# A change to a kernel

A Trainium2 kernel in Tile. Each change is traced through the code before it is run; then its result is given, and at the end why.

## The reference

~~~python
import numpy as np
import jax
import jax.numpy as jnp
def _softmax(x, axis=-1):
    return jax.nn.softmax(x, axis=axis)
def _gelu(x):
    return jax.nn.gelu(x, approximate=True)
def _silu(x):
    return jax.nn.silu(x)
def _sigmoid(x):
    return jax.nn.sigmoid(x)
def _layernorm(x, axis=-1, eps=1e-05):
    m = jnp.mean(x, axis=axis, keepdims=True)
    v = jnp.var(x, axis=axis, keepdims=True)
    return (x - m) / jnp.sqrt(v + eps)
def _scatter_add(tgt, idx, src, axis=0):
    return tgt.at[idx].add(src)
def _segment_sum(src, seg, n):
    return jax.ops.segment_sum(src, seg, n)
kernel_name = 'mk_sandwich_d1_jaxref_r4_343e3b'
def setup_inputs(seed: int=0):
    np.random.seed(seed)
    _w = jnp.asarray
    def _L0_attn_setup():
        import jax, jax.numpy as jnp
        import numpy as np
        H = 16
        G = 4
        THETA = 10000.0
        def _rope(x, cos, sin):
            x0 = x[..., ::2]
            x1 = x[..., 1::2]
            r0 = x0 * cos - x1 * sin
            r1 = x0 * sin + x1 * cos
            return jnp.stack([r0, r1], axis=-1).reshape(x.shape)
        key = jax.random.key(seed)
        ks = jax.random.split(key, 5)
        B, S, D = (2, 512, 256)
        return {'x': jax.random.normal(ks[0], (B, S, D), jnp.float32), 'Wq': jax.random.normal(ks[1], (D, D), jnp.float32) * 0.02, 'Wk': jax.random.normal(ks[2], (D, D // G), jnp.float32) * 0.02, 'Wv': jax.random.normal(ks[3], (D, D // G), jnp.float32) * 0.02, 'Wo': jax.random.normal(ks[4], (D, D), jnp.float32) * 0.02}
    _L0_attn_in = _L0_attn_setup()
    def _L0_ffn_setup():
        import jax, jax.numpy as jnp
        import numpy as np
        THRESH_FACTOR = 0.7
        def ternary_quantize(w):
            delta = THRESH_FACTOR * jnp.mean(jnp.abs(w))
            return jnp.where(w > delta, 1.0, jnp.where(w < -delta, -1.0, 0.0)).astype(w.dtype)
        key = jax.random.key(seed)
        k1, k2, k3 = jax.random.split(key, 3)
        B, S, D_IN, D_OUT = (8, 1024, 256, 256)
        inp = {'input': jax.random.normal(k1, (B, S, D_IN), dtype=jnp.float32), 'weight': jax.random.normal(k2, (D_OUT, D_IN), dtype=jnp.float32) * (1.0 / np.sqrt(D_IN)), 'alpha': jnp.ones((1,), dtype=jnp.float32), 'bias': jax.random.normal(k3, (D_OUT,), dtype=jnp.float32) * (1.0 / np.sqrt(D_IN))}
        return inp
    _L0_ffn_in = _L0_ffn_setup()
    _d = {'L0_attn_x': _L0_attn_in['x'], 'L0_attn_Wq': _L0_attn_in['Wq'], 'L0_attn_Wk': _L0_attn_in['Wk'], 'L0_attn_Wv': _L0_attn_in['Wv'], 'L0_attn_Wo': _L0_attn_in['Wo'], 'L0_ffn_weight': _L0_ffn_in['weight'], 'L0_ffn_alpha': _L0_ffn_in['alpha'], 'L0_ffn_bias': _L0_ffn_in['bias']}
    _x0 = _d['L0_attn_x']
    _d['L0_attn_x'] = jax.random.normal(jax.random.fold_in(jax.random.key(seed), 1), (8, 1024, 256), dtype=_x0.dtype)
    del _x0
    return _d
def reference(L0_attn_x, L0_attn_Wq, L0_attn_Wk, L0_attn_Wv, L0_attn_Wo, L0_ffn_weight, L0_ffn_alpha, L0_ffn_bias):
    def _L0_attn_ref(x, Wq, Wk, Wv, Wo):
        import jax, jax.numpy as jnp
        import numpy as np
        H = 16
        G = 4
        THETA = 10000.0
        def _rope(x, cos, sin):
            x0 = x[..., ::2]
            x1 = x[..., 1::2]
            r0 = x0 * cos - x1 * sin
            r1 = x0 * sin + x1 * cos
            return jnp.stack([r0, r1], axis=-1).reshape(x.shape)
        B, S, D = x.shape
        hd = D // H
        Hkv = H // G
        q = x @ Wq
        k = x @ Wk
        v = x @ Wv
        k = jnp.repeat(k.reshape(B, S, Hkv, hd), G, axis=2)
        v = jnp.repeat(v.reshape(B, S, Hkv, hd), G, axis=2)
        inv = 1.0 / THETA ** (jnp.arange(0, D, 2, dtype=jnp.float32) / D)
        ang = jnp.arange(S, dtype=jnp.float32)[:, None] * inv[None, :]
        q = _rope(q, jnp.cos(ang)[None], jnp.sin(ang)[None])
        angk = ang[:, :hd // 2]
        k = _rope(k, jnp.cos(angk)[None, :, None, :], jnp.sin(angk)[None, :, None, :])
        q = q.reshape(B, S, H, hd).transpose(0, 2, 1, 3)
        k = k.transpose(0, 2, 1, 3)
        v = v.transpose(0, 2, 1, 3)
        scores = jnp.einsum('bhqd,bhkd->bhqk', q, k) / jnp.sqrt(jnp.float32(D))
        p = jax.nn.softmax(scores, axis=-1)
        o = jnp.einsum('bhqk,bhkd->bhqd', p, v)
        o = o.transpose(0, 2, 1, 3).reshape(B, S, D)
        return o @ Wo
    def _L0_ffn_ref(input, weight, alpha, bias):
        import jax, jax.numpy as jnp
        import numpy as np
        THRESH_FACTOR = 0.7
        def ternary_quantize(w):
            delta = THRESH_FACTOR * jnp.mean(jnp.abs(w))
            return jnp.where(w > delta, 1.0, jnp.where(w < -delta, -1.0, 0.0)).astype(w.dtype)
        w_ternary = ternary_quantize(weight)
        w_eff = w_ternary * alpha
        out = jnp.einsum('bsd,od->bso', input, w_eff) + bias
        return out
    x = L0_attn_x
    x = x + _layernorm(_L0_attn_ref(_layernorm(x, axis=-1), L0_attn_Wq, L0_attn_Wk, L0_attn_Wv, L0_attn_Wo), axis=-1)
    x = x + _layernorm(_L0_ffn_ref(_layernorm(x, axis=-1), L0_ffn_weight, L0_ffn_alpha, L0_ffn_bias), axis=-1)
    return x
_drawn_inputs = setup_inputs
def setup_inputs(seed=0):
    import zlib
    import numpy as np
    out = dict(_drawn_inputs(seed))
    spreads = {}
    factors = {'L0_attn_Wq': 3.738, 'L0_attn_Wk': 3.697, 'L0_ffn_bias': 8.0}
    for name, (base, spread) in spreads.items():
        noise = np.random.default_rng([zlib.crc32(name.encode()), seed]).standard_normal(out[name].shape)
        drawn = base * np.exp(spread * noise) if base else spread * noise
        out[name] = jnp.asarray(drawn.astype(out[name].dtype))
    for name, factor in factors.items():
        out[name] = (out[name] * factor).astype(out[name].dtype)
    return out
~~~

## The kernel

This version passes the check below.

~~~python
from contextlib import ExitStack
import concourse.bass as bass
import concourse.tile as tile
from concourse import mybir
from concourse.masks import make_identity
from concourse._compat import with_exitstack
F32 = mybir.dt.float32
F32R = mybir.dt.float32r
AF = mybir.ActivationFunctionType
ALU = mybir.AluOpType
AX = mybir.AxisListType
PSUM = bass.MemoryType.PSUM
DRAM = bass.MemoryType.DRAM
P = 128
H = 16
HKV = 4
G = H // HKV
HD = 16
UT = 4
UQ = UT * P
EPS = 1e-5
THRESH_FACTOR = 0.7
@with_exitstack
def kernel_body(
    ctx: ExitStack,
    tc: tile.TileContext,
    x: bass.AP,
    w_q: bass.AP,
    w_k: bass.AP,
    w_v: bass.AP,
    w_o: bass.AP,
    ffn_w: bass.AP,
    alpha: bass.AP,
    bias: bass.AP,
    cos: bass.AP,
    sin: bass.AP,
    out: bass.AP,
):
    nc = tc.nc
    B, S, D = x.shape
    DK = HKV * HD
    ROT = D + DK
    QKV = ROT + DK
    ND = D // P
    NK = S // P
    UPB = S // UQ
    NU = B * UPB
    const = ctx.enter_context(tc.tile_pool(name="const", bufs=1))
    xp = ctx.enter_context(tc.tile_pool(name="xp", bufs=2))
    small = ctx.enter_context(tc.tile_pool(name="small", bufs=4))
    work = ctx.enter_context(tc.tile_pool(name="work", bufs=2))
    qkp = ctx.enter_context(tc.tile_pool(name="qkp", bufs=1))
    qsp = ctx.enter_context(tc.tile_pool(name="qsp", bufs=2))
    ep = ctx.enter_context(tc.tile_pool(name="ep", bufs=5))
    avp = ctx.enter_context(tc.tile_pool(name="avp", bufs=6))
    tailp = ctx.enter_context(tc.tile_pool(name="tailp", bufs=1))
    dram = ctx.enter_context(tc.tile_pool(name="dram", bufs=3, space=DRAM))
    ps_sc = ctx.enter_context(tc.tile_pool(name="ps_sc", bufs=3, space=PSUM))
    ps_av = ctx.enter_context(tc.tile_pool(name="ps_av", bufs=1, space=PSUM))
    ps_m = ctx.enter_context(tc.tile_pool(name="ps_m", bufs=1, space=PSUM))
    def load_x(u, tag, bufs):
        b, half = divmod(u, UPB)
        t = xp.tile([P, UT, D], F32, tag=tag, name=f"{tag}_{u}", bufs=bufs)
        nc.sync.dma_start(
            out=t, in_=x[b, half * UQ : (half + 1) * UQ, :].rearrange("(t p) d -> p t d", p=P)
        )
        return t
    x_sb = {0: load_x(0, "x", 2)}
    ident = const.tile([P, P], F32, name="ident")
    make_identity(nc, ident)
    ident_r = const.tile([P, P], F32R, name="ident_r")
    nc.vector.tensor_copy(ident_r, ident)
    wqkv = const.tile([P, ND, QKV], F32, name="wqkv")
    for src, lo, n in ((w_q, 0, D), (w_k, D, DK), (w_v, ROT, DK)):
        nc.scalar.dma_start(
            out=wqkv[:, :, lo : lo + n], in_=src.rearrange("(c p) n -> p c n", p=P)
        )
    cos_sb = const.tile([P, NK, ROT // 2], F32, name="cos_sb")
    sin_sb = const.tile([P, NK, ROT], F32, name="sin_sb")
    for half in range(UPB):
        ts = slice(half * UT, (half + 1) * UT)
        nc.sync.dma_start(out=cos_sb[:, ts, :], in_=cos[:, ts, :])
        nc.sync.dma_start(out=sin_sb[:, ts, :], in_=sin[:, ts, :])
        if half == 0:
            x_sb[1] = load_x(1, "x", 2)
    wo_sb = const.tile([P, ND, D], F32, name="wo_sb")
    nc.scalar.dma_start(out=wo_sb, in_=w_o.rearrange("(c p) n -> p c n", p=P))
    bias_bc = const.tile([P, D], F32, name="bias_bc")
    nc.scalar.dma_start(out=bias_bc, in_=bias.partition_broadcast(P))
    alpha_bc = const.tile([P, 1], F32, name="alpha_bc")
    nc.scalar.dma_start(out=alpha_bc, in_=alpha.partition_broadcast(P))
    mhalf = const.tile([P, UT], F32, name="mhalf")
    nc.gpsimd.memset(mhalf, -0.5)
    k_st, v_aug = [], []
    for i in range(3):
        k_st.append(const.tile([P, 2, S], F32R, name=f"k_st{i}"))
        v_aug.append(const.tile([P, NK, HKV, 32], F32, name=f"v_aug{i}"))
    def fill_constant_parts(i):
        for a in range(2):
            nc.gpsimd.memset(k_st[i][64 * a + 32 : 64 * a + 64].bitcast(F32), -1.0)
        nc.gpsimd.memset(v_aug[i], 1.0)
    spare = [True]
    def psum(shape, name, dtype=F32):
        if spare[0]:
            return ps_sc.tile(shape, dtype, tag="sc", name=name)
        return ps_m.tile(shape, dtype, tag="m", name=name)
    wt = const.tile([P, ND, D], F32R, name="wt")
    def prepare_ffn_weight():
        ones = work.tile([P, P], F32, tag="xn", name="ones")
        nc.gpsimd.memset(ones, 1.0)
        fw = tailp.tile([P, ND, D], F32, tag="a", name="fw")
        nc.scalar.dma_start(out=fw, in_=ffn_w.rearrange("(c p) d -> p c d", p=P))
        part = small.tile([P, 1], F32, tag="part", name="part")
        nc.vector.tensor_reduce(part, fw, AX.XY, ALU.add, apply_absolute_value=True)
        tot = psum([P, 1], "tot")
        nc.tensor.matmul(tot, ones, part, start=True, stop=True)
        delta = small.tile([P, 2], F32, tag="delta", name="delta")
        nc.vector.tensor_scalar(
            delta[:, 0:1], tot, 1.0 / (D * D), THRESH_FACTOR, ALU.mult, ALU.mult
        )
        nc.vector.tensor_scalar(delta[:, 1:2], delta[:, 0:1], -1.0, None, ALU.mult)
        up = tailp.tile([P, ND, D], F32, tag="xn2", name="up")
        down = tailp.tile([P, ND, D], F32, tag="x1", name="down")
        nc.vector.tensor_scalar(up, fw, delta[:, 0:1], None, ALU.is_gt)
        nc.vector.tensor_scalar(down, fw, delta[:, 1:2], None, ALU.is_lt)
        nc.vector.tensor_tensor(up, up, down, ALU.subtract)
        pt = psum([P, ND, D], "pt_w")
        for oc in range(ND):
            for dc in range(ND):
                nc.tensor.transpose(
                    pt[:, dc, oc * P : (oc + 1) * P], up[:, oc, dc * P : (dc + 1) * P], ident
                )
        nc.vector.tensor_copy(wt, pt)
    def ln_stats(mv, src, t):
        st = small.tile([P, 6], F32, tag="bnst", name="bnst")
        nc.vector.bn_stats(st, src)
        nc.vector.bn_aggr(mv[:, t, :], st)
    def ln_scales(mv):
        sc = small.tile([P, 2, UT], F32, tag="lnsc", name="lnsc")
        nc.gpsimd.tensor_scalar(sc[:, 0, :], mv[:, :, 0], -1.0, 0.0, ALU.mult, ALU.add)
        ve = small.tile([P, UT], F32, tag="lnve", name="lnve")
        nc.gpsimd.tensor_scalar(ve, mv[:, :, 1], EPS, 1.0, ALU.add, ALU.mult)
        nc.gpsimd.tensor_tensor(sc[:, 1, :], ve, mhalf, ALU.pow)
        return sc
    def ln_apply(dst, src, sc, t):
        nc.gpsimd.tensor_scalar(
            dst, src, sc[:, 0, t : t + 1], sc[:, 1, t : t + 1], ALU.add, ALU.mult
        )
    def new_mv(name):
        return small.tile([P, UT, 2], F32, tag="mv", name=name)
    def transposed(src, tag, name, split=False):
        pt = psum([P, 2, ND, P], f"pt_{name}")
        for t in range(2):
            for c in range(ND):
                nc.tensor.transpose(pt[:, t, c, :], src[:, t, c * P : (c + 1) * P], ident)
        if not split:
            dst = work.tile([P, 2, ND, P], F32, tag=tag, name=name)
            nc.scalar.copy(dst, pt)
            return dst
        hi = work.tile([P, 2, ND, P], F32R, tag=tag + "h", name=name + "h")
        lo = work.tile([P, 2, ND, P], F32R, tag=tag + "l", name=name + "l")
        nc.scalar.copy(hi, pt)
        nc.vector.tensor_tensor(lo, pt, hi.bitcast(F32), ALU.subtract)
        return hi, lo
    q_st, dq = {}, {}
    class Project:
        def __init__(self, u):
            self.u = u
            self.b, self.half = divmod(u, UPB)
            self.xt = {}
            mv = new_mv(f"mv0_{u}")
            for t in range(UT):
                ln_stats(mv, x_sb[u][:, t, :], t)
            self.sc = ln_scales(mv)
            self.rot = qkp.tile([P, UT, ROT], F32, tag="rot", name=f"rot_{u}")
            self.hi = qkp.tile([P, 3, UQ], F32R, tag="hi", name=f"hi_{u}")
            self.lo = qkp.tile([P, 3, UQ], F32R, tag="lo", name=f"lo_{u}")
        def x(self, p):
            u = self.u
            xn = work.tile([P, 2, D], F32, tag="xn", name=f"xn_{u}_{p}")
            for t in range(2):
                ln_apply(xn[:, t, :], x_sb[u][:, 2 * p + t, :], self.sc, 2 * p + t)
            self.xt[p] = transposed(xn, "xt", f"xt_{u}_{p}")
        def p(self, t):
            u, ts, xt = self.u, self.half * UT + t, self.xt[t // 2]
            pq = psum([P, QKV], f"pq_{u}_{t}")
            for c in range(ND):
                nc.tensor.matmul(
                    pq, xt[:, t % 2, c, :], wqkv[:, c, :], start=(c == 0), stop=(c == ND - 1)
                )
            t1 = work.tile([P, ROT], F32, tag="t1", name=f"t1_{u}_{t}")
            t2 = work.tile([P, ROT], F32, tag="t2", name=f"t2_{u}_{t}")
            nc.vector.tensor_tensor(
                t1.rearrange("p (i e) -> p i e", e=2),
                pq[:, :ROT].rearrange("p (i e) -> p i e", e=2),
                cos_sb[:, ts, :].unsqueeze(2).to_broadcast([P, ROT // 2, 2]),
                ALU.mult,
            )
            nc.vector.tensor_tensor(
                t2[:, 0::2], pq[:, 1:ROT:2], sin_sb[:, ts, 0::2], ALU.mult
            )
            nc.vector.tensor_tensor(
                t2[:, 1::2], pq[:, 0:ROT:2], sin_sb[:, ts, 1::2], ALU.mult
            )
            nc.scalar.copy(
                v_aug[self.b % 3][:, ts, :, 0:HD],
                pq[:, ROT:].rearrange("p (r d) -> p r d", d=HD),
            )
            nc.gpsimd.tensor_tensor(self.rot[:, t, :], t1, t2, ALU.add)
        def q(self, p):
            u = self.u
            tok = slice(2 * p * P, 2 * (p + 1) * P)
            pt = psum([P, ND, 2, P], f"ptq_{u}_{p}")
            for c in range(ND):
                for t in range(2):
                    nc.tensor.transpose(
                        pt[:, c, t, :], self.rot[:, 2 * p + t, c * P : (c + 1) * P], ident
                    )
            qt = work.tile([P, ND, 2 * P], F32, tag="qt", name=f"qt_{u}_{p}")
            nc.scalar.copy(qt, pt.rearrange("p c t k -> p c (t k)"))
            hi, lo = self.hi[:, 0:ND, tok], self.lo[:, 0:ND, tok]
            nc.gpsimd.tensor_scalar(hi, qt, 1.0, 0.0, ALU.mult, ALU.add)
            nc.gpsimd.tensor_tensor(lo, qt, hi.bitcast(F32), ALU.subtract)
        def k(self):
            u = self.u
            pt = psum([DK, UQ], f"ptk_{u}")
            for t in range(UT):
                nc.tensor.transpose(pt[:, t * P : (t + 1) * P], self.rot[:, t, D:ROT], ident)
            qt = work.tile([P, UQ], F32, tag="qt", name=f"kt_{u}")
            nc.scalar.copy(qt[:DK], pt)
            hi, lo = self.hi[:DK, ND, :], self.lo[:DK, ND, :]
            nc.gpsimd.tensor_scalar(hi, qt[:DK], 1.0, 0.0, ALU.mult, ALU.add)
            nc.gpsimd.tensor_tensor(lo, qt[:DK], hi.bitcast(F32), ALU.subtract)
            dk, dq[u] = [], []
            for i, part in enumerate((self.hi, self.lo)):
                dk.append(dram.tile([DK, UQ], F32, tag=f"dk{i}", name=f"dk{i}_{u}"))
                nc.sync.dma_start(out=dk[i], in_=part[0:DK, ND, :].bitcast(F32))
                dq[u].append(dram.tile([P, ND, UQ], F32, tag=f"dq{i}", name=f"dq{i}_{u}"))
                nc.sync.dma_start(out=dq[u][i], in_=part[:, 0:ND, :].bitcast(F32))
            keys = slice(self.half * UQ, (self.half + 1) * UQ)
            for band, i in enumerate((0, 1, 0)):
                for a in range(2):
                    rows = slice(64 * a + HD * band, 64 * a + HD * band + HD)
                    nc.sync.dma_start(
                        out=k_st[self.b % 3][rows, :, keys].bitcast(F32),
                        in_=dk[i].rearrange("(r a d) t -> a d r t", a=2, d=HD)[a],
                    )
    def stack_queries(u):
        q_st[u] = qsp.tile([P, G, 2, UQ], F32R, tag="qs", name=f"qs_{u}")
        for band, i in enumerate((0, 0, 1)):
            for a in range(2):
                rows = slice(64 * a + HD * band, 64 * a + HD * band + HD)
                nc.sync.dma_start(
                    out=q_st[u][rows].bitcast(F32),
                    in_=dq[u][i][64 * a : 64 * a + 64].rearrange("(j d) c t -> d j c t", d=HD),
                )
    mx = {}
    NROW = 3 * HD
    def max_half(n, r2):
        i, m = divmod(n, NK)
        u, j = divmod(i, G)
        ch, t = divmod(m, UT)
        ks = k_st[(u // UPB) % 3]
        if m == 0 and r2 == 0:
            mx[i] = small.tile([P, 2, UT, 2, 2], F32, tag="mx", name=f"mx_{i}")
        sc = ps_sc.tile([P, 2, 512], F32, tag="sc", name=f"sm_{i}_{m}_{r2}")
        for a in range(2):
            rows = slice(64 * a, 64 * a + NROW)
            nc.tensor.matmul(
                sc[:, a, :],
                q_st[u][rows, j, r2, t * P : (t + 1) * P],
                ks[rows, r2, ch * 512 : (ch + 1) * 512],
                start=True,
                stop=True,
            )
        nc.vector.tensor_reduce(mx[i][:, ch, t, :, r2], sc, AX.X, ALU.max)
    mhl = {}
    def shift_split(i):
        m = mx.pop(i)
        mc = small.tile([P, UT, 2, 2], F32, tag="mc", name=f"mc_{i}")
        nc.vector.tensor_tensor(mc, m[:, 0], m[:, 1], ALU.max)
        hl = mhl[i] = small.tile([P, UT, 2, 2, 2], F32R, tag="mhl", name=f"mhl_{i}")
        nc.vector.tensor_copy(hl[:, :, :, 0, :], mc)
        nc.vector.tensor_tensor(
            hl[:, :, :, 1, :], mc, hl[:, :, :, 0, :].bitcast(F32), ALU.subtract
        )
    def shift_rows(i):
        u, j = divmod(i, G)
        hl = mhl.pop(i)
        pm = psum([8, UQ], f"pm_{i}", F32R)
        for t in range(UT):
            nc.tensor.transpose(
                pm[:, t * P : (t + 1) * P],
                hl[:, t].rearrange("p a l r -> p (a l r)"),
                ident_r,
            )
        mh = work.tile([8, UQ], F32, tag="mh", name=f"mh_{i}")
        nc.scalar.copy(mh, pm.bitcast(F32))
        for a in range(2):
            for l in range(2):
                row, src = 64 * a + NROW + l, 4 * a + 2 * l
                nc.sync.dma_start(
                    out=q_st[u][row : row + 1, j, :, :].bitcast(F32), in_=mh[src : src + 2, :]
                )
    es, av_ps, av_sb = {}, {}, {}
    def exp_half(n, r2):
        i, kt = divmod(n, NK)
        u, j = divmod(i, G)
        ks = k_st[(u // UPB) % 3]
        sc = ps_sc.tile([P, 2, 512], F32, tag="sc", name=f"se_{i}_{kt}_{r2}")
        for a in range(2):
            rows = slice(64 * a, 64 * a + NROW + 2)
            nc.tensor.matmul(
                sc[:, a, :],
                ks[rows, r2, kt * P : (kt + 1) * P],
                q_st[u][rows, j, r2, :],
                start=True,
                stop=True,
            )
        e = es[n, r2] = ep.tile([P, 2, 512], F32, tag="e", name=f"e_{i}_{kt}_{r2}")
        nc.scalar.activation(e, sc, AF.Exp, scale=1.0 / D**0.5)
    def av_step(n):
        i, kt = divmod(n, NK)
        u, j = divmod(i, G)
        va = v_aug[(u // UPB) % 3]
        if kt == 0:
            av_ps[0] = ps_av.tile([P, UQ], F32, tag="av", name=f"av_{i}")
        e = [es.pop((n, r2)) for r2 in range(2)]
        for r in (1, 2, 3, 0):
            nc.tensor.matmul(
                av_ps[0][32 * r : 32 * r + 32, :],
                va[:, kt, r, :],
                e[r // 2][:, r % 2, :],
                start=(kt == 0),
                stop=(kt == NK - 1),
            )
        if kt == NK - 1:
            a = avp.tile([P, UQ], F32, tag="avsb", name=f"avsb_{i}")
            nc.scalar.copy(a, av_ps[0])
            av_sb[u, j] = a
    class Tail:
        def __init__(self, u):
            self.u = u
            self.xr = load_x(u, "xr", 1)
            self.a = tailp.tile([P, UT, D], F32, tag="a", name=f"a_{u}")
            self.mv = new_mv(f"mv1_{u}")
            self.on, self.ot, self.xs = {}, {}, {}
        def n(self, t):
            u = self.u
            pt = psum([P, G, HKV, 32], f"po_{u}_{t}")
            for j in range(G):
                nc.tensor.transpose(
                    pt[:, j].rearrange("p r d -> p (r d)"),
                    av_sb[u, j][:, t * P : (t + 1) * P],
                    ident,
                )
            rec = small.tile([P, G, HKV], F32, tag="rec", name=f"rec_{u}_{t}")
            nc.vector.reciprocal(rec, pt[:, :, :, HD])
            if t % 2 == 0:
                self.on[t // 2] = work.tile([P, 2, D], F32, tag="on", name=f"on_{u}_{t}")
            nc.vector.tensor_tensor(
                self.on[t // 2][:, t % 2, :].rearrange("p (r j d) -> p j r d", r=HKV, d=HD),
                pt[:, :, :, 0:HD],
                rec.unsqueeze(3).to_broadcast([P, G, HKV, HD]),
                ALU.mult,
            )
        def o(self, p):
            self.ot[p] = transposed(self.on[p], "ot", f"ot_{self.u}_{p}")
        def w(self, p):
            pa = psum([P, 2, D], f"pa_{self.u}_{p}")
            for t in range(2):
                for c in range(ND):
                    nc.tensor.matmul(
                        pa[:, t, :],
                        self.ot[p][:, t, c, :],
                        wo_sb[:, c, :],
                        start=(c == 0),
                        stop=(c == ND - 1),
                    )
            nc.scalar.copy(self.a[:, 2 * p : 2 * p + 2, :], pa)
            for t in range(2 * p, 2 * p + 2):
                ln_stats(self.mv, self.a[:, t, :], t)
            if p == 1:
                self.middle()
        def middle(self):
            u, a = self.u, self.a
            sc = ln_scales(self.mv)
            x1 = self.x1 = tailp.tile([P, UT, D], F32, tag="x1", name=f"x1_{u}")
            mv = new_mv(f"mv2_{u}")
            for t in range(UT):
                ln_apply(a[:, t, :], a[:, t, :], sc, t)
                nc.gpsimd.tensor_tensor(x1[:, t, :], a[:, t, :], self.xr[:, t, :], ALU.add)
                ln_stats(mv, x1[:, t, :], t)
            sc = ln_scales(mv)
            self.xn2 = tailp.tile([P, UT, D], F32, tag="xn2", name=f"xn2_{u}")
            for t in range(UT):
                ln_apply(self.xn2[:, t, :], x1[:, t, :], sc, t)
            self.ff = tailp.tile([P, UT, D], F32, tag="a", name=f"f_{u}")
            self.mv = new_mv(f"mv3_{u}")
        def x(self, p):
            self.xs[p] = transposed(
                self.xn2[:, 2 * p : 2 * p + 2, :], "xt2", f"xt2_{self.u}_{p}", split=True
            )
        def f(self, p):
            pf = psum([P, 2, D], f"pf_{self.u}_{p}")
            for t in range(2):
                for i in range(2 * ND):
                    nc.tensor.matmul(
                        pf[:, t, :],
                        self.xs[p][i // ND][:, t, i % ND, :],
                        wt[:, i % ND, :],
                        start=(i == 0),
                        stop=(i == 2 * ND - 1),
                    )
            f = self.ff[:, 2 * p : 2 * p + 2, :]
            nc.vector.scalar_tensor_tensor(
                f, pf, alpha_bc, bias_bc.unsqueeze(1).to_broadcast([P, 2, D]), ALU.mult, ALU.add
            )
            for t in range(2 * p, 2 * p + 2):
                ln_stats(self.mv, self.ff[:, t, :], t)
            if p == 1:
                self.end()
        def end(self):
            b, half = divmod(self.u, UPB)
            sc = ln_scales(self.mv)
            for t in range(UT):
                ln_apply(self.ff[:, t, :], self.ff[:, t, :], sc, t)
                nc.gpsimd.tensor_tensor(
                    self.x1[:, t, :], self.x1[:, t, :], self.ff[:, t, :], ALU.add
                )
            nc.sync.dma_start(
                out=out[b, half * UQ : (half + 1) * UQ, :].rearrange("(t p) d -> p t d", p=P),
                in_=self.x1,
            )
    LEAD = 12
    SPU = G * NK
    NSTEP = NU * SPU
    todo = {}
    def at(step, f, *args):
        todo.setdefault(max(step, -LEAD), []).append((f, args))
    projects, tails = {}, {}
    def begin_project(u):
        projects[u] = Project(u)
    def begin_tail(u):
        tails[u] = Tail(u)
    def part(of, u, name, *args):
        getattr(of[u], name)(*args)
    def load(u):
        x_sb[u] = load_x(u, "x", 2)
    P_PARTS = (("x", 0), ("x", 1), ("p", 0), ("p", 1), ("q", 0), ("p", 2), ("p", 3), ("q", 1), ("k",))
    T_PARTS = (
        (0, "n", 0), (2, "n", 1), (3, "o", 0), (5, "n", 2), (6, "w", 0), (8, "n", 3),
        (9, "o", 1), (11, "w", 1), (18, "x", 0), (20, "x", 1), (22, "f", 0), (24, "f", 1),
    )
    for u in range(2, NU):
        start = SPU * u - LEAD - 4 - 2 * SPU
        at(start - 8, load, u)
        at(start - 1, begin_project, u)
        for k, (name, *args) in enumerate(P_PARTS):
            at(start + 1 + (k * SPU) // len(P_PARTS), part, projects, u, name, *args)
        at(SPU * (u - 1) + 1, stack_queries, u)
    for u in range(NU - 1):
        start = SPU * (u + 1) + 2
        at(start - 1, begin_tail, u)
        for k, name, *args in T_PARTS:
            at(start + k, part, tails, u, name, *args)
    with tc.manual_schedule(engines={mybir.EngineType.PE}):
        begin_project(0)
        fill_constant_parts(0)
        begin_project(1)
        for u in range(2):
            for name, *args in P_PARTS:
                part(projects, u, name, *args)
            stack_queries(u)
        prepare_ffn_weight()
        fill_constant_parts(1)
        fill_constant_parts(2)
        spare[0] = False
        for n in range(-LEAD, NSTEP + 1):
            for r2 in range(2):
                if 0 <= n < NSTEP:
                    exp_half(n, r2)
                if n + LEAD < NSTEP:
                    max_half(n + LEAD, r2)
                if r2 == 0 and n > 0:
                    av_step(n - 1)
            if n + LEAD < NSTEP and (n + LEAD) % NK == NK - 1:
                shift_split((n + LEAD) // NK)
            if NK <= n + LEAD <= NSTEP and (n + LEAD) % NK == 0:
                shift_rows((n + LEAD) // NK - 1)
            for f, args in todo.pop(n, ()):
                f(*args)
        spare[0] = True
        begin_tail(NU - 1)
        for _, name, *args in T_PARTS:
            part(tails, NU - 1, name, *args)
def _tables(S, D, DK):
    import numpy as np
    inv = np.float32(1.0) / np.float32(10000.0) ** (
        np.arange(0, D, 2, dtype=np.float32) / np.float32(D)
    )
    ang = np.arange(S, dtype=np.float32)[:, None] * inv[None, :]
    ang = np.concatenate([ang] + [ang[:, : HD // 2]] * (DK // HD), axis=1)
    c, s = np.cos(ang), np.sin(ang)
    sin = np.stack([-s, s], axis=-1).reshape(S, D + DK)
    return [
        np.ascontiguousarray(a.reshape(S // P, P, -1).transpose(1, 0, 2)).astype(np.float32)
        for a in (c, sin)
    ]
_INS = [
    "L0_attn_x",
    "L0_attn_Wq",
    "L0_attn_Wk",
    "L0_attn_Wv",
    "L0_attn_Wo",
    "L0_ffn_weight",
    "L0_ffn_alpha",
    "L0_ffn_bias",
]
def kernel(**inputs):
    import numpy as np
    import concourse.bacc as bacc
    from concourse.bass_utils import run_bass_kernel_spmd
    nc = bacc.Bacc("TRN2", target_bir_lowering=False, num_devices=1)
    given = {name: np.ascontiguousarray(inputs[name]) for name in _INS}
    shape = given["L0_attn_x"].shape
    cos, sin = _tables(shape[1], shape[2], given["L0_attn_Wk"].shape[1])
    given["rope_cos"], given["rope_sin"] = cos, sin
    arrays, args = {}, []
    for name, a in given.items():
        arrays[f"in_{name}"] = a
        args.append(
            nc.dram_tensor(
                f"in_{name}", a.shape, mybir.dt.from_np(a.dtype), kind="ExternalInput"
            ).ap()
        )
    args.append(nc.dram_tensor("out_x", shape, F32, kind="ExternalOutput").ap())
    with tile.TileContext(nc, schedule_with_timeline_sim=True) as tc:
        kernel_body(tc, *args)
    r = run_bass_kernel_spmd(nc, [arrays], core_ids=[0])
    return r.results[0]["out_x"]
~~~

## The check

Each version is built for the chip and then run in the instruction-level simulator with its race detector on. The run must end, and the outputs must be finite and agree with the reference within bounds. A version can fail by a data race, a semaphore race, a deadlock, NaN or inf, wrong values, a read of memory that it has not written, or a refusal by the build. The simulator fills memory that was never written with NaN and refuses most reads of bytes that still belong to an earlier tile. Tile gives a tile its slot at its first write; tiles of one tag take their slots in the order in which the code first writes them, while other ready work may be reordered; a deadlock over slots is found when the kernel is built.

## Change 1, to the kernel above

~~~diff
--- before.py
+++ after.py
@@ -50,14 +50,13 @@
     small = ctx.enter_context(tc.tile_pool(name="small", bufs=4))
     work = ctx.enter_context(tc.tile_pool(name="work", bufs=2))
     qkp = ctx.enter_context(tc.tile_pool(name="qkp", bufs=1))
-    qsp = ctx.enter_context(tc.tile_pool(name="qsp", bufs=2))
-    ep = ctx.enter_context(tc.tile_pool(name="ep", bufs=5))
-    avp = ctx.enter_context(tc.tile_pool(name="avp", bufs=6))
+    ep = ctx.enter_context(tc.tile_pool(name="ep", bufs=4))
+    avp = ctx.enter_context(tc.tile_pool(name="avp", bufs=5))
     tailp = ctx.enter_context(tc.tile_pool(name="tailp", bufs=1))
     dram = ctx.enter_context(tc.tile_pool(name="dram", bufs=3, space=DRAM))
-    ps_sc = ctx.enter_context(tc.tile_pool(name="ps_sc", bufs=3, space=PSUM))
+    ps_mx = ctx.enter_context(tc.tile_pool(name="ps_mx", bufs=2, space=PSUM))
+    ps_e = ctx.enter_context(tc.tile_pool(name="ps_e", bufs=3, space=PSUM))
     ps_av = ctx.enter_context(tc.tile_pool(name="ps_av", bufs=1, space=PSUM))
-    ps_m = ctx.enter_context(tc.tile_pool(name="ps_m", bufs=1, space=PSUM))
     def load_x(u, tag, bufs):
         b, half = divmod(u, UPB)
         t = xp.tile([P, UT, D], F32, tag=tag, name=f"{tag}_{u}", bufs=bufs)
@@ -91,7 +90,11 @@
     nc.scalar.dma_start(out=alpha_bc, in_=alpha.partition_broadcast(P))
     mhalf = const.tile([P, UT], F32, name="mhalf")
     nc.gpsimd.memset(mhalf, -0.5)
-    k_st, v_aug = [], []
+    k_st, v_aug, q_st = [], [], []
+    for i in range(2):
+        q_st.append(const.tile([P, G, 2, UQ], F32R, name=f"q_st{i}"))
+        for a in range(2):
+            nc.vector.memset(q_st[i][64 * a + 32 : 64 * a + 64].bitcast(F32), 0.0)
     for i in range(3):
         k_st.append(const.tile([P, 2, S], F32R, name=f"k_st{i}"))
         v_aug.append(const.tile([P, NK, HKV, 32], F32, name=f"v_aug{i}"))
@@ -99,11 +102,13 @@
         for a in range(2):
             nc.gpsimd.memset(k_st[i][64 * a + 32 : 64 * a + 64].bitcast(F32), -1.0)
         nc.gpsimd.memset(v_aug[i], 1.0)
-    spare = [True]
+    spare = [1]
     def psum(shape, name, dtype=F32):
         if spare[0]:
-            return ps_sc.tile(shape, dtype, tag="sc", name=name)
-        return ps_m.tile(shape, dtype, tag="m", name=name)
+            spare[0] += 1
+            if spare[0] % 5 < 2:
+                return ps_mx.tile(shape, dtype, tag="sm", name=name)
+        return ps_e.tile(shape, dtype, tag="se", name=name)
     wt = const.tile([P, ND, D], F32R, name="wt")
     def prepare_ffn_weight():
         ones = work.tile([P, P], F32, tag="xn", name="ones")
@@ -148,21 +153,22 @@
         )
     def new_mv(name):
         return small.tile([P, UT, 2], F32, tag="mv", name=name)
-    def transposed(src, tag, name, split=False):
-        pt = psum([P, 2, ND, P], f"pt_{name}")
+    def transposed(src, tag, name):
+        pt = psum([P, 2, ND, P], f"pt_{name}", src.dtype)
         for t in range(2):
             for c in range(ND):
-                nc.tensor.transpose(pt[:, t, c, :], src[:, t, c * P : (c + 1) * P], ident)
-        if not split:
-            dst = work.tile([P, 2, ND, P], F32, tag=tag, name=name)
-            nc.scalar.copy(dst, pt)
-            return dst
-        hi = work.tile([P, 2, ND, P], F32R, tag=tag + "h", name=name + "h")
-        lo = work.tile([P, 2, ND, P], F32R, tag=tag + "l", name=name + "l")
-        nc.scalar.copy(hi, pt)
-        nc.vector.tensor_tensor(lo, pt, hi.bitcast(F32), ALU.subtract)
-        return hi, lo
-    q_st, dq = {}, {}
+                nc.tensor.transpose(
+                    pt[:, t, c, :],
+                    src[:, t, c * P : (c + 1) * P],
+                    ident if src.dtype == F32 else ident_r,
+                )
+        dst = work.tile([P, 2, ND, P], src.dtype, tag=tag, name=name)
+        nc.scalar.copy(dst, pt if src.dtype == F32 else pt.bitcast(F32))
+        return dst
+    def split(hi, lo, src):
+        nc.gpsimd.tensor_scalar(hi, src, 1.0, 0.0, ALU.mult, ALU.add)
+        nc.gpsimd.tensor_tensor(lo, src, hi.bitcast(F32), ALU.subtract)
+    dq = {}
     class Project:
         def __init__(self, u):
             self.u = u
@@ -171,16 +177,15 @@
             mv = new_mv(f"mv0_{u}")
             for t in range(UT):
                 ln_stats(mv, x_sb[u][:, t, :], t)
-            self.sc = ln_scales(mv)
+            sc = ln_scales(mv)
+            self.xn = qkp.tile([P, UT, D], F32, tag="xn", name=f"xn_{u}")
+            for t in range(UT):
+                ln_apply(self.xn[:, t, :], x_sb[u][:, t, :], sc, t)
             self.rot = qkp.tile([P, UT, ROT], F32, tag="rot", name=f"rot_{u}")
             self.hi = qkp.tile([P, 3, UQ], F32R, tag="hi", name=f"hi_{u}")
             self.lo = qkp.tile([P, 3, UQ], F32R, tag="lo", name=f"lo_{u}")
         def x(self, p):
-            u = self.u
-            xn = work.tile([P, 2, D], F32, tag="xn", name=f"xn_{u}_{p}")
-            for t in range(2):
-                ln_apply(xn[:, t, :], x_sb[u][:, 2 * p + t, :], self.sc, 2 * p + t)
-            self.xt[p] = transposed(xn, "xt", f"xt_{u}_{p}")
+            self.xt[p] = transposed(self.xn[:, 2 * p : 2 * p + 2, :], "xt", f"xt_{self.u}_{p}")
         def p(self, t):
             u, ts, xt = self.u, self.half * UT + t, self.xt[t // 2]
             pq = psum([P, QKV], f"pq_{u}_{t}")
@@ -188,25 +193,23 @@
                 nc.tensor.matmul(
                     pq, xt[:, t % 2, c, :], wqkv[:, c, :], start=(c == 0), stop=(c == ND - 1)
                 )
-            t1 = work.tile([P, ROT], F32, tag="t1", name=f"t1_{u}_{t}")
-            t2 = work.tile([P, ROT], F32, tag="t2", name=f"t2_{u}_{t}")
-            nc.vector.tensor_tensor(
-                t1.rearrange("p (i e) -> p i e", e=2),
-                pq[:, :ROT].rearrange("p (i e) -> p i e", e=2),
-                cos_sb[:, ts, :].unsqueeze(2).to_broadcast([P, ROT // 2, 2]),
-                ALU.mult,
-            )
-            nc.vector.tensor_tensor(
-                t2[:, 0::2], pq[:, 1:ROT:2], sin_sb[:, ts, 0::2], ALU.mult
-            )
-            nc.vector.tensor_tensor(
-                t2[:, 1::2], pq[:, 0:ROT:2], sin_sb[:, ts, 1::2], ALU.mult
-            )
             nc.scalar.copy(
                 v_aug[self.b % 3][:, ts, :, 0:HD],
                 pq[:, ROT:].rearrange("p (r d) -> p r d", d=HD),
             )
-            nc.gpsimd.tensor_tensor(self.rot[:, t, :], t1, t2, ALU.add)
+            qk = work.tile([P, ROT], F32, tag="qk", name=f"qk_{u}_{t}")
+            nc.scalar.copy(qk, pq[:, :ROT])
+            rot = self.rot[:, t, :]
+            nc.gpsimd.tensor_tensor(
+                rot.rearrange("p (i e) -> p i e", e=2),
+                qk.rearrange("p (i e) -> p i e", e=2),
+                cos_sb[:, ts, :].unsqueeze(2).to_broadcast([P, ROT // 2, 2]),
+                ALU.mult,
+            )
+            t2 = work.tile([P, ROT], F32, tag="t2", name=f"t2_{u}_{t}")
+            nc.gpsimd.tensor_tensor(t2[:, 0::2], qk[:, 1::2], sin_sb[:, ts, 0::2], ALU.mult)
+            nc.gpsimd.tensor_tensor(t2[:, 1::2], qk[:, 0::2], sin_sb[:, ts, 1::2], ALU.mult)
+            nc.gpsimd.tensor_tensor(rot, rot, t2, ALU.add)
         def q(self, p):
             u = self.u
             tok = slice(2 * p * P, 2 * (p + 1) * P)
@@ -218,9 +221,7 @@
                     )
             qt = work.tile([P, ND, 2 * P], F32, tag="qt", name=f"qt_{u}_{p}")
             nc.scalar.copy(qt, pt.rearrange("p c t k -> p c (t k)"))
-            hi, lo = self.hi[:, 0:ND, tok], self.lo[:, 0:ND, tok]
-            nc.gpsimd.tensor_scalar(hi, qt, 1.0, 0.0, ALU.mult, ALU.add)
-            nc.gpsimd.tensor_tensor(lo, qt, hi.bitcast(F32), ALU.subtract)
+            split(self.hi[:, 0:ND, tok], self.lo[:, 0:ND, tok], qt)
         def k(self):
             u = self.u
             pt = psum([DK, UQ], f"ptk_{u}")
@@ -228,9 +229,7 @@
                 nc.tensor.transpose(pt[:, t * P : (t + 1) * P], self.rot[:, t, D:ROT], ident)
             qt = work.tile([P, UQ], F32, tag="qt", name=f"kt_{u}")
             nc.scalar.copy(qt[:DK], pt)
-            hi, lo = self.hi[:DK, ND, :], self.lo[:DK, ND, :]
-            nc.gpsimd.tensor_scalar(hi, qt[:DK], 1.0, 0.0, ALU.mult, ALU.add)
-            nc.gpsimd.tensor_tensor(lo, qt[:DK], hi.bitcast(F32), ALU.subtract)
+            split(self.hi[:DK, ND, :], self.lo[:DK, ND, :], qt[:DK])
             dk, dq[u] = [], []
             for i, part in enumerate((self.hi, self.lo)):
                 dk.append(dram.tile([DK, UQ], F32, tag=f"dk{i}", name=f"dk{i}_{u}"))
@@ -246,12 +245,11 @@
                         in_=dk[i].rearrange("(r a d) t -> a d r t", a=2, d=HD)[a],
                     )
     def stack_queries(u):
-        q_st[u] = qsp.tile([P, G, 2, UQ], F32R, tag="qs", name=f"qs_{u}")
         for band, i in enumerate((0, 0, 1)):
             for a in range(2):
                 rows = slice(64 * a + HD * band, 64 * a + HD * band + HD)
                 nc.sync.dma_start(
-                    out=q_st[u][rows].bitcast(F32),
+                    out=q_st[u % 2][rows].bitcast(F32),
                     in_=dq[u][i][64 * a : 64 * a + 64].rearrange("(j d) c t -> d j c t", d=HD),
                 )
     mx = {}
@@ -263,12 +261,12 @@
         ks = k_st[(u // UPB) % 3]
         if m == 0 and r2 == 0:
             mx[i] = small.tile([P, 2, UT, 2, 2], F32, tag="mx", name=f"mx_{i}")
-        sc = ps_sc.tile([P, 2, 512], F32, tag="sc", name=f"sm_{i}_{m}_{r2}")
+        sc = ps_mx.tile([P, 2, 512], F32, tag="sm", name=f"sm_{i}_{m}_{r2}")
         for a in range(2):
             rows = slice(64 * a, 64 * a + NROW)
             nc.tensor.matmul(
                 sc[:, a, :],
-                q_st[u][rows, j, r2, t * P : (t + 1) * P],
+                q_st[u % 2][rows, j, r2, t * P : (t + 1) * P],
                 ks[rows, r2, ch * 512 : (ch + 1) * 512],
                 start=True,
                 stop=True,
@@ -300,25 +298,25 @@
             for l in range(2):
                 row, src = 64 * a + NROW + l, 4 * a + 2 * l
                 nc.sync.dma_start(
-                    out=q_st[u][row : row + 1, j, :, :].bitcast(F32), in_=mh[src : src + 2, :]
+                    out=q_st[u % 2][row : row + 1, j, :, :].bitcast(F32), in_=mh[src : src + 2, :]
                 )
     es, av_ps, av_sb = {}, {}, {}
     def exp_half(n, r2):
         i, kt = divmod(n, NK)
         u, j = divmod(i, G)
         ks = k_st[(u // UPB) % 3]
-        sc = ps_sc.tile([P, 2, 512], F32, tag="sc", name=f"se_{i}_{kt}_{r2}")
+        e = es[n, r2] = ep.tile([P, 2, 512], F32, tag="e", name=f"e_{i}_{kt}_{r2}")
         for a in range(2):
-            rows = slice(64 * a, 64 * a + NROW + 2)
+            rows = slice(64 * a, 64 * a + 64)
+            sc = ps_e.tile([P, 512], F32, tag="se", name=f"se_{i}_{kt}_{r2}_{a}")
             nc.tensor.matmul(
-                sc[:, a, :],
+                sc,
                 ks[rows, r2, kt * P : (kt + 1) * P],
-                q_st[u][rows, j, r2, :],
+                q_st[u % 2][rows, j, r2, :],
                 start=True,
                 stop=True,
             )
-        e = es[n, r2] = ep.tile([P, 2, 512], F32, tag="e", name=f"e_{i}_{kt}_{r2}")
-        nc.scalar.activation(e, sc, AF.Exp, scale=1.0 / D**0.5)
+            nc.scalar.activation(e[:, a, :], sc, AF.Exp, scale=1.0 / D**0.5)
     def av_step(n):
         i, kt = divmod(n, NK)
         u, j = divmod(i, G)
@@ -392,29 +390,34 @@
                 nc.gpsimd.tensor_tensor(x1[:, t, :], a[:, t, :], self.xr[:, t, :], ALU.add)
                 ln_stats(mv, x1[:, t, :], t)
             sc = ln_scales(mv)
-            self.xn2 = tailp.tile([P, UT, D], F32, tag="xn2", name=f"xn2_{u}")
+            xn = tailp.tile([P, UT, D], F32, tag="xn2", name=f"xn2_{u}")
+            self.hi = tailp.tile([P, UT, D], F32R, tag="xh2", name=f"xh2_{u}")
+            self.lo = tailp.tile([P, UT, D], F32R, tag="xl2", name=f"xl2_{u}")
             for t in range(UT):
-                ln_apply(self.xn2[:, t, :], x1[:, t, :], sc, t)
+                ln_apply(xn[:, t, :], x1[:, t, :], sc, t)
+                if t % 2:
+                    ts = slice(t - 1, t + 1)
+                    split(self.hi[:, ts, :], self.lo[:, ts, :], xn[:, ts, :])
             self.ff = tailp.tile([P, UT, D], F32, tag="a", name=f"f_{u}")
             self.mv = new_mv(f"mv3_{u}")
-        def x(self, p):
-            self.xs[p] = transposed(
-                self.xn2[:, 2 * p : 2 * p + 2, :], "xt2", f"xt2_{self.u}_{p}", split=True
-            )
+        def x(self, p, l):
+            src = (self.hi, self.lo)[l][:, 2 * p : 2 * p + 2, :]
+            self.xs[p, l] = transposed(src, f"xt2{l}", f"xt2{l}_{self.u}_{p}")
         def f(self, p):
             pf = psum([P, 2, D], f"pf_{self.u}_{p}")
             for t in range(2):
                 for i in range(2 * ND):
                     nc.tensor.matmul(
                         pf[:, t, :],
-                        self.xs[p][i // ND][:, t, i % ND, :],
+                        self.xs[p, i // ND][:, t, i % ND, :],
                         wt[:, i % ND, :],
                         start=(i == 0),
                         stop=(i == 2 * ND - 1),
                     )
             f = self.ff[:, 2 * p : 2 * p + 2, :]
-            nc.vector.scalar_tensor_tensor(
-                f, pf, alpha_bc, bias_bc.unsqueeze(1).to_broadcast([P, 2, D]), ALU.mult, ALU.add
+            nc.scalar.activation(f, pf, AF.Identity, scale=alpha_bc)
+            nc.gpsimd.tensor_tensor(
+                f, f, bias_bc.unsqueeze(1).to_broadcast([P, 2, D]), ALU.add
             )
             for t in range(2 * p, 2 * p + 2):
                 ln_stats(self.mv, self.ff[:, t, :], t)
@@ -450,12 +453,13 @@
     P_PARTS = (("x", 0), ("x", 1), ("p", 0), ("p", 1), ("q", 0), ("p", 2), ("p", 3), ("q", 1), ("k",))
     T_PARTS = (
         (0, "n", 0), (2, "n", 1), (3, "o", 0), (5, "n", 2), (6, "w", 0), (8, "n", 3),
-        (9, "o", 1), (11, "w", 1), (18, "x", 0), (20, "x", 1), (22, "f", 0), (24, "f", 1),
+        (9, "o", 1), (11, "w", 1), (20, "x", 0, 0), (22, "x", 0, 1), (24, "x", 1, 0),
+        (26, "x", 1, 1), (28, "f", 0), (31, "f", 1),
     )
     for u in range(2, NU):
         start = SPU * u - LEAD - 4 - 2 * SPU
-        at(start - 8, load, u)
-        at(start - 1, begin_project, u)
+        at(start - 16, load, u)
+        at(start - 6, begin_project, u)
         for k, (name, *args) in enumerate(P_PARTS):
             at(start + 1 + (k * SPU) // len(P_PARTS), part, projects, u, name, *args)
         at(SPU * (u - 1) + 1, stack_queries, u)
@@ -475,7 +479,7 @@
         prepare_ffn_weight()
         fill_constant_parts(1)
         fill_constant_parts(2)
-        spare[0] = False
+        spare[0] = 0
         for n in range(-LEAD, NSTEP + 1):
             for r2 in range(2):
                 if 0 <= n < NSTEP:
@@ -490,7 +494,7 @@
                 shift_rows((n + LEAD) // NK - 1)
             for f, args in todo.pop(n, ()):
                 f(*args)
-        spare[0] = True
+        spare[0] = 1
         begin_tail(NU - 1)
         for _, name, *args in T_PARTS:
             part(tails, NU - 1, name, *args)
~~~

### Trace

1. Hunks in order.
- Pools: `qsp` goes, `ep` 5→4, `avp` 6→5; PSUM becomes `ps_mx` (2), `ps_e` (3), `ps_av` (1).
- `q_st`: two const tiles [128,4,2,512], rows 32–63 and 96–127 zeroed.
- `psum()`: rotates between tags "sm" and "se".
- `transposed` follows `src.dtype`; `split` becomes a GpSimd helper.
- `Project`: a whole-unit `xn` in `qkp`; rotary moves to GpSimd from an ACT copy `qk`.
- `stack_queries`, `max_half`, `shift_rows`: index `q_st[u % 2]`.
- `exp_half`: 64 rows, one bank per `a`, two activations.
- `Tail`: tiles `xh2`, `xl2`; `x(p, l)`; FFN scale on ACT, bias on GpSimd.
- Schedule: `T_PARTS` now reaches offset 31; load and project begin earlier.

2. PSUM. "sm" is [128,2,512] fp32, 4096 bytes, two banks, times 2 = 4. The largest "se" tile is 512 fp32, one bank, times 3 = 3. `ps_av` is 1. The total of 8 is exactly the bank count.

3. SBUF bytes per partition, small tiles padded to 32.
- const: 512+512+3072+5120+10240+2048+1024+32+32+24576+12288+2048+32768 = 94272.
- xp 12288; small 576·4 = 2304.
- work: 512+2048+2048+2048+1280+1280+2048·4 = 17408, times 2 = 34816.
- qkp 4096+5120+6144+6144 = 21504; ep 16384; avp 10240; tailp 5·4096 = 20480.
- The sum is 212288. The Trainium skill's SBUF page gives about 208 KiB usable, 212992. It fits, with a few hundred bytes left.

4. Do the 14 extra contraction rows bring in garbage? `exp_half` reads `slice(64 * a, 64 * a + 64)`. Rows 0–47 come from `stack_queries`, 48–49 from `shift_rows`, and 50–63 are zero from the new memset. On the other side `k_st` holds -1.0 there, so each product is 0.

5. Query reuse: `stack_queries(u)` runs at 32(u-1)+1. The last exp of unit u-2 is at 32(u-1)-1, so program order is right and tracked accesses order the DMA after the reads. The first max of unit u is at step 32u-12, after the stack.

6. `qkp` "xn" has one slot, yet `begin_project(1)` precedes unit 0's `x` parts. Could that lock? `xn_1` waits for unit 0's four-by-two transposes. Those need `xn_0`, already written, PSUM, and ACT copies into two `xt` slots. None of them needs GpSimd work queued behind `xn_1`, so it proceeds. Later, unit u's begin at 32u-86 follows unit u-1's second `x` at 32u-108 (u=3: 10 against -12).

7. Exp slots: when exp(n,0) is written, e(n-1,0) and e(n-1,1) are live; that makes 3 of 4. The remaining e(n,1) follows `av_step(n-1)` on PE. Each score bank is released by its own activation, whose e slot was freed by av(n-2), issued in step n-1. No cycle.

8. `avp` 5: unit u's four tiles are last read by `n` 3 at 32(u+1)+10. Unit u+1 copies its first tile at +8 (fifth slot) and its second at +16, after that read.

9. Operands. GpSimd reads `qk`, `cos_sb`, `f`, `bias_bc`, all SBUF; `pq` and `pf` leave PSUM through ACT. `AF.Identity` with `scale=alpha_bc` is a [128,1] pointer scale, which the ScalarE page allows. F32R transposes use `ident_r` into an F32R PSUM tile, and `hi`, `lo` are already rounded. In exp the two row tiles write separate banks, so no row-tile collision arises.

10. Does every scheduled part run? `S=1024`, `UQ=512`, `UPB=2`, `NU=16`, `SPU=4*8=32`, `NSTEP=512`. The loop is `range(-LEAD, NSTEP + 1)`, so the last n is 512. Tail u registers `at(start + k, ...)` with `start = SPU * (u + 1) + 2`.
- u=0: start 34, last part at 65. `begin_tail(1)` is also at 65, inserted later, so order holds.
- u=7: start 258, last part at 289, run.
- u=14: start 482. `(28, "f", 0)` falls at 510 and runs. `(31, "f", 1)` falls at 513.
Nothing pops step 513. The old last offset was 24, giving 506.

11. Is the lost part made up elsewhere? After the loop only `begin_tail(NU - 1)` and unit 15's parts run; `todo` is not drained. `f(1)` of unit 14 is therefore never traced, and with it `if p == 1: self.end()`. `end` holds the only store of `out[b, half * UQ : ...]`. With u=14, b=7 and half=0, `out[7, 0:512, :]` is never written.

12. Does the omission stop the build or run instead? `f_14` and `x1_14` have fewer readers, so their slots are released after `f(0)` and after the normalisation; unit 15 can take them. The unwritten half of `f_14` is not read, since `ln_stats` for it lies in the missing `f(1)`. The run therefore ends normally.

13. Weighing. The lost part is certain on every schedule: 512 of 8192 output rows receive no write. Never-written memory is NaN in the simulator, so the output should show NaN in batch 7's first half. Finite wrong values would appear only if the output buffer were pre-filled. The tight SBUF total is the lesser risk. The forecast is NaN in the output.

Verdict before the run: it produces NaN or inf (chance of passing: 3 in 100).

### Result

The version produced NaN or inf.

~~~text
output 0 (8, 1024, 256): relative error nan (under 2e-2 is asked for); farthest at (7, 0, 0): nan for 2.1900999546051025; 131072 of 2097152 elements are not finite
~~~

## Trying a fix

Steps 10 and 11 name the fault: `(31, "f", 1)` puts unit 14's last part at step 513. The message agrees: the farthest element is (7, 0, 0), and 131072 = 512 · 256 elements are the unwritten `out[7, 0:512, :]`. The offset must be at most 30.

~~~diff
--- before.py
+++ after.py
@@ -455,5 +455,5 @@
         (0, "n", 0), (2, "n", 1), (3, "o", 0), (5, "n", 2), (6, "w", 0), (8, "n", 3),
         (9, "o", 1), (11, "w", 1), (20, "x", 0, 0), (22, "x", 0, 1), (24, "x", 1, 0),
-        (26, "x", 1, 1), (28, "f", 0), (31, "f", 1),
+        (26, "x", 1, 1), (28, "f", 0), (30, "f", 1),
     )
     for u in range(2, NU):
~~~

Unit 14's `f(1)` now lands on 482 + 30 = 512, the last step of the loop, so `end` stores the missing rows. Its operands come from `x(1, 0)` at offset 24 and `x(1, 1)` at offset 26, and `begin_tail(u + 1)` still follows at offset 31. No tile is added. The closer spacing only tightens the wait for an "se" slot. As every other output element was finite, the remaining risk is a value error hidden behind the NaN. Chance of passing: 93 in 100.

The patched version passed the check.

The pass confirms that `f(1)` of unit 14, and the store in `end`, now run inside the loop; the patched version was not run on a chip. The patch cures the fault and keeps the whole change, giving up one step between `f(0)` and `f(1)`. "The offset must be at most 30" holds for this `start` and loop bound. By the code, running what is left in `todo` after the loop and before unit 15's tail should also mend it; that was not run.

## Why change 1 failed

The rule comes from the code: a part filed with `at` runs only if the loop reaches its step, and nothing after the loop empties `todo`. Before the change, the smaller last offset in `T_PARTS` kept the last tail filed there, unit 14's, inside that loop. A chip would be harmed too: the program has no store for those rows, whatever their memory holds.

The trace in hindsight. The forecast was right. Steps 10 and 11 decided it, and step 12 explained why the run still ends. The patched version keeps the same pools and passes, so the tight space, the const `q_st` tiles, the four `ep` slots and the five `avp` slots are no fault in its run. The trace named no second fault, and the run showed none.

To carry over. When a change moves offsets in a hand-built step schedule, compute the largest step of the last unit filed in it against the loop's bound, and check that whatever remains in the table is run after the loop.
